# A change to a kernel

A Trainium2 kernel in raw Bass. Each change is traced through the code before it is run; then its result is given, and at the end why.

## The inputs

From the reference program:

~~~python
kernel_name = 'mk_xattn_ffn_d1_seqx_r8_339f2f'
~~~

The reference program's inputs, by name, type and shape:

~~~text
x: float32 [16, 56, 256]
ctx_2048: float32 [16, 1500, 256]
L0_xattn_q_w: float32 [256, 2048]
L0_xattn_q_b: float32 [2048]
L0_xattn_k_w: float32 [256, 2048]
L0_xattn_k_b: float32 [2048]
L0_xattn_v_w: float32 [256, 2048]
L0_xattn_v_b: float32 [2048]
L0_xattn_ki_w: float32 [256, 2048]
L0_xattn_ki_b: float32 [2048]
L0_xattn_vi_w: float32 [256, 2048]
L0_xattn_vi_b: float32 [2048]
L0_xattn_o_w: float32 [2048, 256]
L0_xattn_o_b: float32 [256]
L0_xattn_nq_s: float32 [2048]
L0_xattn_nkt_s: float32 [2048]
L0_xattn_nki_s: float32 [2048]
L0_ffn_router_w: float32 [32, 256]
L0_ffn_expert_bias: float32 [32]
L0_ffn_gate_w: float32 [32, 128, 256]
L0_ffn_up_w: float32 [32, 128, 256]
L0_ffn_down_w: float32 [32, 256, 128]
L0_ffn_shared_gate_w: float32 [128, 256]
L0_ffn_shared_up_w: float32 [128, 256]
L0_ffn_shared_down_w: float32 [256, 128]
~~~

## The kernel

This version passes the check below. Parts that the changes do not touch are left out, as marked.

~~~python
import concourse.bass as bass
from concourse import mybir
from contextlib import ExitStack
F32 = mybir.dt.float32
F32R = mybir.dt.float32r
ACT = mybir.ActivationFunctionType
ALU = mybir.AluOpType
ds = bass.ds
P = 128
B, S, DIM = 16, 56, 256
NC = DIM // P
N = B * S
# ... lines 13 to 15 left out
HS = H * S
HALF = HS // 2
IMG_TILES = -(-N_IMG // P)
TXT_TILES = -(-(L - N_IMG) // P)
TILES = IMG_TILES + TXT_TILES
ROWS = [min(P, N_IMG - P * t) for t in range(IMG_TILES)] + \
       [min(P, L - N_IMG - P * t) for t in range(TXT_TILES)]
LONE = IMG_TILES - 1
# ... lines 24 to 27 left out
TOK = 112
WB = DIM + 2
# ... lines 30 to 32 left out
E, K_TOP, I = 32, 4, 128
ALPHA = 7.0
SMALL = {"qb": 0, "nq": 16, "kb": 32, "nk": 64, "vb": 96, "ob": 128, "end": 130}
# ... lines 36 to 62 left out
def layer_norm(nc, ctx, tag, xT, keep, banks, sem):
    make, sem = sem, lambda n: make(f"{tag}_{n}")
    sums, centred, squared, var, var_eps, rstd, rstd_wide, done = [
        sem(n) for n in ("sums", "centred", "squared", "var", "var_eps", "rstd", "rstd_wide", "done")]
# ... lines 67 to 70 left out
    def tensor(pe, ones, ident, meanwhile=(lambda: None, lambda: None)):
        for half in range(2):
# ... lines 73 to 87 left out
        for i in range(NTOK):
            half, at = divmod(TOK * i, N // 2)
# ... lines 90 to 92 left out
    def vector(dve, meanwhile=(lambda: None, lambda: None)):
        dve.wait_ge(sums, 1)
        for c in range(NC):
            nc.vector.scalar_tensor_tensor(keep(c), wide, -1.0 / DIM, xT[:, c, :].rearrange("p (h n) -> p h n", h=2),
                                           ALU.mult, ALU.add).then_inc(centred, 1)
        meanwhile[0]()
        dve.wait_ge(var, 1)
        nc.vector.tensor_scalar(var_sb[:, :], compact[0:TOK, :], 1.0 / DIM, EPS_LN, ALU.mult, ALU.add)\
# ... lines 101 to 103 left out
        for c in range(NC):
            nc.vector.tensor_tensor(keep(c), keep(c), wide, ALU.mult).then_inc(done, 1)
# ... lines 106 to 113 left out
    return tensor, scalar, vector, pool, done
def build(nc, xT_in, ctx_in, lone_in, qw_in, kw_in, kwb_in, vw_in, small_in, router_in, bias_in, ffn_in, out):
    ctx = ExitStack()
    with ctx:
        def sb(name, shape, dt=F32, stack=ctx):
# ... lines 119 to 125 stand in the diff
        ones = sb("ones", [P, P])
        minus_half = sb("minus_half", [P, 16])
        attn = ExitStack()
        with attn:
            small = sb("small", [P, SMALL["end"]], stack=attn)
# ... lines 131 to 138 left out
            u_stage = sb("u_stage", [P, U_RING, 4, N], stack=attn)
            u_raw = sb("u_raw", [P, 4, HS], stack=attn)
            q_rms_wide = sb("q_rms_wide", [P, N], stack=attn)
            is_safe = sb("is_safe", [1, 1], mybir.dt.int32, attn)
            u_stored = [sem(f"u_stored{i}", attn) for i in range(U_RING)]
            u_dram = nc.dram_tensor("absorbed_queries", [H, P, 4, N], F32, kind="Internal").ap()
# ... lines 145 to 162 left out
def prologue(nc, xT_in, kwb_in, small_in, psum, xT, ident, ones, minus_half, zeros, small, key_scale, bias_high,
             bias_low, v_bias, x_high, x_low, gram_high, gram_low, lin_rows, lin_pick, ones_r, square_w):
    ctx = ExitStack()
    with ctx:
        sb = lambda n, s, dt=F32: ctx.enter_context(nc.sbuf_tensor(n, s, dt))
        spent = []
        def sem(n):
            spent.append(nc.alloc_semaphore(name=n))
            return spent[-1]
# ... lines 172 to 200 left out
        def _(sp):
            sp.dma_start(xT[:, :, :], xT_in).then_inc(x_loaded, 16)
            sp.dma_start(small[:, :], small_in).then_inc(small_loaded, 16)
# ... lines 204 to 208 left out
        def _(gp):
            nc.gpsimd.memset(ident[:, :], 0.0).then_inc(ident_ready, 1)
            nc.gpsimd.memset(ones[:, :], 1.0).then_inc(const_ready, 1)
# ... lines 212 to 221 left out
        def _(pe):
            def gram(heads):
                for h in heads:
                    pe.wait_ge(kw_split, h + 1)
                    for s in range(2):
                        high, low = [x[:, h % 2, s * WB:(s + 1) * WB] for x in (kw_high, kw_low)]
# ... lines 228 to 243 left out
            nc.tensor.matmul(psum[:, 0, 0:2], ones[:, :], bb_cols[:, :], start=True, stop=True).then_inc(cols_wide, 1)
# ... lines 245 to 266 left out
        def _(dve):
            dve.wait_ge(const_ready, 1)
            nc.vector.tensor_copy(ones_r[:, :], ones[:, :])
            nc.vector.tensor_scalar(lin_pick[:, :], ones[:, :], 0.0, None, ALU.mult).then_inc(pick_ready, 1)
            dve.wait_ge(pick_ready, 1)
            for row in (0, 32):
                nc.vector.tensor_copy(lin_pick[row:row + 1, :], ones[row:row + 1, :]).then_inc(pick_ready, 1)
            dve.wait_ge(small_loaded, 16)
            for s in range(2):
                nc.vector.scalar_tensor_tensor(key_scale[:, s, :], nk[:, s, :], float(D) ** -0.5, nq, ALU.mult,
                                               ALU.mult).then_inc(scale_ready, 1)
# ... lines 278 to 281 left out
            nc.vector.tensor_tensor(v_bias[:, :], vb[:, 0, :], vb[:, 1, :], ALU.add).then_inc(scale_ready, 1)
            dve.wait_ge(bias_high_ready, 1)
            nc.vector.tensor_tensor(bias_diagonal[1], bias_cols[:, :, :], bias_diagonal[0].bitcast(F32),
                                    ALU.subtract).then_inc(bias_split, 1)
# ... lines 286 to 289 left out
            def square_weights():
                dve.wait_ge(square_w_zero, 1)
                dve.wait_ge(scale_ready, 2)
                nc.vector.tensor_copy(square_w[:, :, 0], ones[:, 0:H]).then_inc(square_w_ready, 1)
                for h in range(H):
                    nc.vector.tensor_tensor(square_w[:, h, 1 + 2 * h:3 + 2 * h], key_scale[:, :, h], key_scale[:, :, h],
                                            ALU.mult).then_inc(square_w_ready, 1)
            def split(heads):
                for h in heads:
                    dve.wait_ge(kw_high_ready, h + 1)
                    nc.vector.tensor_tensor(kw_low[:, h % 2, :], kw[:, h % KW, :], kw_high[:, h % 2, :].bitcast(F32),
                                            ALU.subtract).then_inc(kw_split, 1)
# ... lines 302 to 311 left out
            nc.vector.tensor_tensor(gram_low[:, :, :, :].rearrange("p s c n -> p (s c) n"),
                                    psum[:, GRAM:GRAM + 4, 0:WB],
                                    gram_high[:, :, :, :].bitcast(F32).rearrange("p s c n -> p (s c) n"),
                                    ALU.subtract).then_inc(gram_split, 1)
# ... lines 316 to 321 left out
            nc.vector.tensor_tensor(lin_low[:, :, 0:DIM], psum[:, 1:3, 0:DIM], lin_rows[:, :, 0:DIM].bitcast(F32),
                                    ALU.subtract).then_inc(lin_ready, 1)
            for s in range(2):
                nc.vector.tensor_tensor(lin_low[:, s, DIM:WB], psum[:, 0, s:s + 1].to_broadcast([P, WB - DIM]),
                                        lin_rows[:, s, DIM:WB].bitcast(F32), ALU.subtract).then_inc(lin_ready, 1)
# ... lines 327 to 329 left out
def project(nc, qw_in, kw_in, psum, ident, minus_half, zeros, small, key_scale, bias_high, bias_low, x_high, x_low,
            square_w, u_dram, beta_dram, u_stage, u_raw, q_rms_wide, is_safe, u_stored, banks_set, first_tiles):
    ctx = ExitStack()
    with ctx:
        sb = lambda n, s, dt=F32: ctx.enter_context(nc.sbuf_tensor(n, s, dt))
        sem = lambda n: ctx.enter_context(nc.semaphore(n))
# ... lines 336 to 373 left out
        def emptied(unit):
            kind = unit[0]
# ... lines 376 to 426 left out
        def sync_stores(sp, s, heads=range(H - U_RING, H)):
# ... lines 428 to 430 left out
        def tensor(pe):
# ... lines 432 to 483 left out
            at = claim(("flip",))
# ... lines 485 to 492 left out
            for half in range(2):
                at = claim(("wide", half))
# ... lines 495 to 502 left out
            at = claim(("flat",))
# ... lines 504 to 572 left out
        def vector(dve):
            V = nc.vector
            def weights_q(h):
                dve.wait_ge(wq_high_ready, h + 1)
                V.tensor_tensor(wq_low[:, h % WRING, :], wq_stage[:, h % LOADS, :],
                                wq_high[:, h % WRING, :].bitcast(F32), ALU.subtract).then_inc(wq_split, 1)
# ... lines 579 to 624 left out
            V.tensor_scalar(q_ms[:, :], sums[:, :, 0], 1.0 / INNER, EPS_RMS, ALU.mult, ALU.add).then_inc(q_ms_ready, 1)
# ... lines 626 to 629 left out
            for step in (1, 2):
                dve.wait_ge(q_rms_ready, 1)
                dve.wait_ge(bound_step, step)
                V.tensor_tensor(bound_sq[:, :], bound_sq[:, :], q_rms[:, :], ALU.mult).then_inc(bound_step, 1)
# ... lines 634 to 644 left out
            V.tensor_tensor(beta[:, :].rearrange("p (h n) -> p h n", h=2), psum[0:2 * H, BETA:BETA + 2, 0:HALF],
                            q_rms_wide[0:2 * H, :].rearrange("p (h n) -> p h n", h=2), ALU.mult).then_inc(beta_ready, 1)
# ... lines 647 to 652 left out
def attend(nc, ctx_in, lone_in, qw_in, kw_in, psum, ident, minus_half, zeros, small, key_scale, bias_high, bias_low, x_high,
# ... lines 654 to 656 left out
    with ctx:
        sb = lambda n, s, dt=F32: ctx.enter_context(nc.sbuf_tensor(n, s, dt))
        spent = []
        def sem(n):
            spent.append(nc.alloc_semaphore(name=n))
            return spent[-1]
# ... lines 663 to 686 left out
        def first_betas(sp, s):
            sp.dma_start(beta_wide[:, s, :].rearrange("p (h q) -> p h q", h=H),
                         beta_rows[s, :, 0:S].partition_broadcast(P)).then_inc(beta_loaded[s], 16)
# ... lines 690 to 711 left out
        def first_low(gp):
            nat = slice(DIM, 2 * DIM)
            for t in range(PREP):
# ... lines 715 to 718 left out
                nc.gpsimd.tensor_tensor(c_twice[:, t, 0:DIM], stage[:, t, nat], c_low[:, t, nat].bitcast(F32),
                                        ALU.add).then_inc(stage_used, 1)
# ... lines 721 to 749 left out
        at = 2 * HS + DIM + 1
# ... lines 751 to 798 left out
        def _(sp):
# ... lines 800 to 804 left out
            def load_rms(it, s, signal):
                sp.dma_start(rms_batch[:, s, :], q_rms_wide[:, ds(S * it, S)]).then_inc(signal, 16)
            def load_u(it, s, signal):
                load_rms(it, s, signal)
                for r in (2 * s, 2 * s + 1):
                    sp.dma_start(u_raw[:, r, :].rearrange("p (h q) -> p h q", h=H),
                                 u_dram[:, :, r, ds(S * it, S)].rearrange("h p q -> p h q")).then_inc(signal, 16)
# ... lines 812 to 814 left out
            def load_beta(it, s):
                sp.dma_start(beta_wide[:, s, :].rearrange("p (h q) -> p h q", h=H),
                             beta_rows[s, :, ds(S * it, S)].partition_broadcast(P)).then_inc(beta_loaded[s], 16)
# ... lines 818 to 954 left out
            with sp.Else():
                for s in range(2):
                    sp.sem_inc(u_loaded[s], 48)
                batches(sp, body_of(True), tail)
        @block.tensor
        def _(pe):
            pe.sem_inc(scores_done, CREDIT["scores_done"])
            pe.sem_inc(av_done, CREDIT["av_done"])
            pe.sem_inc(sum_wide, CREDIT["sum_wide"])
            pe.sem_inc(max_scores, CREDIT["max_scores"])
# ... lines 965 to 1009 left out
            def average(it, u):
# ... lines 1011 to 1015 left out
                first, last_tile = t in (0, IMG_TILES), t in (LONE - 1, TILES - 1)
# ... lines 1017 to 1093 left out
        def _(act):
            act.sem_inc(exp_done, CREDIT["exp_done"])
            act.sem_inc(o_copied, CREDIT["o_copied"])
            act.sem_inc(sum_copied, CREDIT["sum_copied"])
            def copy(out, in_, **kw):
                return nc.scalar.activation(out, in_, ACT.Copy, **kw)
            def prepare(it, t):
# ... lines 1101 to 1105 left out
                copy(c_high[:, k, :], stage[:, st, :]).then_inc(ctx_high, 1)
            def split_u(it, s, half):
# ... lines 1108 to 1111 left out
                copy(u_high[:, 2 * s:2 * s + 2, cols], u_raw[:, 2 * s:2 * s + 2, cols]).then_inc(u_high_ready, 1)
# ... lines 1113 to 1124 left out
            def split_lone(it, half):
                act.wait_ge(lone_summed, 2 * it + half + 1)
                act.wait_ge(scores_done, UNITS * (it - 1) + 2 * LONE + half + 1 + CREDIT["scores_done"])
                copy(lone_high[:, half, :], lone_terms[:, half, :]).then_inc(lone_high_ready, 1)
            def copy_o(it, half):
                act.wait_ge(av_done, AVERAGES * it + averaged(UNITS - 2 + half) + CREDIT["av_done"])
                act.wait_ge(o_stored[TEXT], 32 * it + CREDIT["o_stored"])
                copy(o_raw[:, 2:4, cols_of(half)], psum[:, O + 2 * half:O + 2 * half + 2, 0:HALF]).then_inc(o_copied, 1)
            def copy_sum(it, s, half):
# ... lines 1134 to 1136 left out
                copy(sum_row[0:1, 2 * s + half, :], psum[0:1, GRAM, 0:HALF]).then_inc(sum_copied, 1)
# ... lines 1138 to 1169 left out
            def maxima(it):
                act.wait_ge(max_u_scaled, 2 * (it + 1))
                copy(u_high[:, :, :], u_raw[:, :, :]).then_inc(max_u_high, 1)
                for t in range(TILES):
                    act.wait_ge(max_loaded, 16 * (TILES * it + t + 1))
                    act.wait_ge(max_scores, TILES * it + t + CREDIT["max_scores"])
                    copy(c_high[:, MAX_SLOT, :], stage[:, MAX_SLOT, :]).then_inc(max_high, 1)
# ... lines 1177 to 1183 left out
        def _(dve):
            dve.sem_inc(probs_split, CREDIT["probs_split"])
            dve.sem_inc(sum_added, CREDIT["sum_added"])
            dve.sem_inc(sum_split, CREDIT["sum_split"])
            dve.sem_inc(recip_ready, CREDIT["recip_ready"])
            dve.sem_inc(norm_summed, CREDIT["norm_summed"])
            dve.sem_inc(max_tile_done, CREDIT["max_tile_done"])
# ... lines 1191 to 1229 left out
            def add(it, u):
# ... lines 1231 to 1249 left out
            def terms_of_lone(it, half):
# ... lines 1251 to 1256 left out
                nc.vector.scalar_tensor_tensor(terms, u_raw[:, 1, cols_of(half)], lone_keys[:, ds(NC * it + 1, 1)],
                                               terms, ALU.mult, ALU.add).then_inc(lone_summed, 1)
# ... lines 1259 to 1300 left out
            def maxima(it):
# ... lines 1302 to 1307 left out
                for t in range(TILES):
# ... lines 1309 to 1313 left out
                    nc.vector.tensor_tensor(max_twice[:, 0:DIM], stage[:, MAX_SLOT, nat],
                                            c_low[:, MAX_SLOT, nat].bitcast(F32), ALU.add).then_inc(max_terms, 1)
                    dve.wait_ge(max_terms, T + 1)
                    dve.wait_ge(max_scores, T + 1 + CREDIT["max_scores"])
                    nc.vector.tensor_tensor_reduce(out=junk[:, :], in0=psum[:, GRAM, 0:DIM + 1], in1=max_twice,
                                                   scale=1.0 / INNER, scalar=EPS_RMS, op0=ALU.mult,
                                                   op1=ALU.add, accum_out=max_ms[:, one]).then_inc(max_summed, 1)
# ... lines 1321 to 1336 left out
                    dve.sem_inc(max_tile_done, 1)
                dve.wait_ge(max_summed, TILES * (it + 1))
                nc.vector.tensor_tensor(max_inverse, max_ms, max_root, ALU.mult).then_inc(max_steps, 1)
# ... lines 1340 to 1349 left out
                nc.vector.tensor_scalar(negative, max_cols, -1.0, None, ALU.mult).then_inc(max_found, 1)
# ... lines 1351 to 1368 left out
        def _(gp):
            gp.sem_inc(stage_used, CREDIT["stage_used"])
            gp.sem_inc(o_scaled, CREDIT["o_scaled"])
            gp.sem_inc(lone_split, CREDIT["lone_split"])
# ... lines 1373 to 1381 left out
            def twice(it, t):
# ... lines 1383 to 1386 left out
                if t == LONE:
                    nc.gpsimd.tensor_tensor(lone_row[:, :], stage[:, st, 0:DIM]
                                            .rearrange("p (c n) -> p c n", c=NC)[:, :, 0],
                                            zeros[:, :].to_broadcast([P, NC]), ALU.add).then_inc(lone_copied, 1)
                nat = slice(DIM, 2 * DIM)
                nc.gpsimd.tensor_tensor(c_twice[:, slot(t, TWICE_RING), 0:DIM], stage[:, st, nat],
                                        c_low[:, k, nat].bitcast(F32), ALU.add).then_inc(stage_used, 1)
            def scale_rows(s, heads, rms):
                at = u_raw[:, 2 * s:2 * s + 2, heads.start * S:heads.stop * S].rearrange("p r (h q) -> p r h q", q=S)
                wide = rms.unsqueeze(1).unsqueeze(1).to_broadcast([P, 2, heads.stop - heads.start, S])
                return nc.gpsimd.tensor_tensor(at, at, wide, ALU.mult)
            def scale_u(it, s, half):
                if half == 0:
                    gp.wait_ge(u_loaded[s], 48 * (it + 1))
                scale_rows(s, slice(8 * half, 8 * half + 8), rms_batch[:, s, :]).then_inc(u_scaled, 1)
            def scale_first(s, half):
                gp.wait_ge(u_loaded[s], 48)
                scale_rows(s, slice(8 * half, 8 * half + 8), q_rms_wide[:, 0:S]).then_inc(u_scaled, 1)
            def first_rows(heads, n):
                at = slice(heads.start * S, heads.stop * S)
                raw, high, low = [x[:, 0:2, at] for x in (u_raw, u_high, u_low)]
                scale_rows(IMAGE, heads, q_rms_wide[:, 0:S]).then_inc(first_split, 1)
                gp.wait_ge(first_split, n + 1)
                nc.gpsimd.tensor_copy(high, raw).then_inc(first_split, 1)
                gp.wait_ge(first_split, n + 2)
                nc.gpsimd.tensor_tensor(low, raw, high.bitcast(F32), ALU.subtract).then_inc(first_split, 1)
# ... lines 1413 to 1418 left out
            def split_lone(it, half):
                gp.wait_ge(lone_high_ready, 2 * it + half + 1)
                nc.gpsimd.tensor_tensor(lone_low[:, half, :], lone_terms[:, half, :], lone_high[:, half, :].bitcast(F32),
                                        ALU.subtract).then_inc(lone_split, 1)
            def scale_o(it, s, half):
# ... lines 1424 to 1430 left out
                at = o_raw[:, 2 * s:2 * s + 2, cols]
                nc.gpsimd.tensor_tensor(at, at, recip_wide[:, s, cols].unsqueeze(1).to_broadcast([P, 2, HALF]),
                                        ALU.mult).then_inc(o_scaled, 1)
# ... lines 1434 to 1465 left out
            def maxima(it):
                gp.wait_ge(max_u_loaded, 16 * 8 * (it + 1))
                for s in range(2):
                    scale_rows(s, slice(0, H), rms_batch[:, s, :]).then_inc(max_u_scaled, 1)
# ... lines 1470 to 1482 left out
            gp.sem_inc(u_scaled, 2)
            gp.sem_inc(u_high_ready, 2)
            gp.sem_inc(u_split, 2)
# ... lines 1486 to 1494 left out
def outputs(nc, vw_in, psum, xT, zeros, small, v_bias, o_dram, spent):
    ctx = ExitStack()
    with ctx:
        sb = lambda n, s, dt=F32: ctx.enter_context(nc.sbuf_tensor(n, s, dt))
        sem = lambda n: ctx.enter_context(nc.semaphore(n))
        LOADS, RING, OW_RING, VCOLS, WCOLS = 4, 2, 3, 3 * DIM, 2 * DIM
# ... lines 1501 to 1594 left out
        def _(dve):
# ... lines 1596 to 1601 left out
            def average(n):
                dve.wait_ge(o_high_ready, n + 1)
                V.tensor_tensor(o_low[:, n % RING, :, :], o_stage[:, n % LOADS, :, :],
                                o_high[:, n % RING, :, :].bitcast(F32), ALU.subtract).then_inc(o_split, 1)
            def take(n):
                h = n // 2
                dve.wait_ge(v_high_ready, n + 1)
                V.scalar_tensor_tensor(v_low[:, n % RING, :], psum[:, V_BANK + n % 4, 0:HALF], v_bias[:, h:h + 1],
                                       v_high[:, n % RING, :].bitcast(F32), ALU.add, ALU.subtract).then_inc(v_split, 1)
# ... lines 1611 to 1620 left out
            for half in range(2):
                dve.wait_ge(y_done, 2 * (H - 1) + half + 1)
                for c in range(NC):
                    at = xT[:, c, half * HALF:(half + 1) * HALF]
                    V.scalar_tensor_tensor(at, psum[:, Y + 2 * half + c, 0:HALF],
                                           small[:, SMALL["ob"] + c:SMALL["ob"] + c + 1], at, ALU.add, ALU.add)\
# ... lines 1627 to 1629 left out
        def _(gp):
            nc.clear_and_free_semaphores(spent)
            for h in range(H):
                gp.wait_ge(vw_high_ready, h + 1)
                nc.gpsimd.tensor_tensor(vw_low[:, h % RING, :], v_stage[:, h % LOADS, 0:WCOLS],
                                        vw_high[:, h % RING, :].bitcast(F32), ALU.subtract)
                gp.wait_ge(ow_high_ready, h + 1)
                nc.gpsimd.tensor_tensor(ow_low[:, h % OW_RING, :], v_stage[:, h % LOADS, WCOLS:VCOLS],
                                        ow_high[:, h % OW_RING, :].bitcast(F32), ALU.subtract).then_inc(w_split, 1)
def experts(nc, router_in, bias_in, ffn_in, out, probs_dram, psum, xT, ident, ones, minus_half):
    ctx = ExitStack()
    with ctx:
        sb = lambda n, s, dt=F32: ctx.enter_context(nc.sbuf_tensor(n, s, dt))
        sem = lambda n: ctx.enter_context(nc.semaphore(n))
        RT = N // P
# ... lines 1645 to 1650 stand in the diff
        e_bias = sb("e_bias", [P, E])
        logit, absolute, u, w, lnw, big, small, mask, score = [
            sb(n, [P, RT, E]) for n in ("logit", "absolute", "exp_abs", "one_plus", "ln_one_plus", "log1p_big",
                                        "log1p_small", "mask", "score")]
        ranked, picked = sb("ranked", [P, RT, E + 4]), sb("picked", [P, RT, E + 4])
# ... lines 1656 to 1662 stand in the diff
        gate, gated, scaled_gate, up, h = [sb(n, [P, 2, N // 2]) for n in ("gate", "gated", "scaled_gate", "up", "h")]
        h_high, h_low = sb("h_high", [P, 2, N // 2], F32R), sb("h_low", [P, 2, N // 2], F32R)
        HN = N // 2
        DOWN, GATE_UP = 0, 4
        router_loaded, x_high_ready, x_split = (
            sem("router_loaded"), sem("ffn_x_high_ready"), sem("ffn_x_split"))
        logits_done, chain, act_chain = sem("logits_done"), sem("router_chain"), sem("router_act")
# ... lines 1670 to 1676 stand in the diff
                             "h_high_ready", "h_split", "down_done")]
        out_ready = sem("out_ready")
        ln_pe, ln_act, ln_dve, ln_pool, ln_done = layer_norm(
            nc, ctx, "ln2", xT, lambda c: xn[:, c, :].rearrange("p (h n) -> p h n", h=2), psum[:, 0:3, :], sem)
        block = ctx.enter_context(nc.Block())
        def triples(eng, body):
            body(0, True)
            with eng.Fori(1, (E + 1) // RING) as k:
                body(k, False)
        @block.sync
        def _(sp):
            def load_weights(e, i):
                sp.wait_ge(w_split, e - RING + 1 + credit["w_split"])
                sp.dma_start(w_stage[:, i, :], ffn_in[ds(e, 1), :, :].rearrange("a p n -> p (a n)"))\
# ... lines 1691 to 1702 stand in the diff
            def body(k, first):
# ... lines 1704 to 1710 stand in the diff
                sp.wait_ge(out_ready, c + 1)
                sp.dma_start(out[:, c, :], xT[:, c, :]).then_inc(out_stored, 16)
# ... lines 1713 to 1727 stand in the diff
            triples(gp, body)
        @block.tensor
        def _(pe):
            pe.sem_inc(down_done, credit["down_done"])
            def three(out, high, low, rhigh, rlow, start, stop):
                nc.tensor.matmul(out, high, rhigh, start=start, stop=False)
                nc.tensor.matmul(out, high, rlow, start=False, stop=False)
                return nc.tensor.matmul(out, low, rhigh, start=False, stop=stop)
            ln_pe(pe, ones, ident)
            pe.wait_ge(router_loaded, 32)
            pe.wait_ge(ln_done, NC)
            for i in range(RT):
                for c in range(NC):
                    last = nc.tensor.matmul(psum[:, 3, i * E:(i + 1) * E], xn[:, c, i * P:(i + 1) * P],
# ... lines 1742 to 1744 left out
            def gate_up(k, j):
                i, half, v = j // 2, j % 2, 2 * RING * k + j
                if half == 0:
                    pe.wait_ge(w_split, RING * k + i + 1 + credit["w_split"])
                pe.wait_ge(up_clipped, v - 1 + credit["clipped"])
                for m in range(2):
                    for c in range(NC):
                        cols = slice(m * DIM + c * P, m * DIM + (c + 1) * P)
                        r = slice(half * HN, (half + 1) * HN)
                        last = three(psum[:, GATE_UP + 2 * half + m, 0:HN], w_high[:, i, cols], w_low[:, i, cols],
                                     x_high[:, c, r], x_low[:, c, r], c == 0, c == NC - 1)
# ... lines 1756 to 1786 stand in the diff
                down((E + 1) // RING - 1, j, False, True)
        @block.scalar
        def _(act):
            copy = lambda out, in_: nc.scalar.activation(out, in_, ACT.Copy)
            def split(e, i, k_loads):
                act.wait_ge(w_loaded[i], 16 * k_loads)
                act.wait_ge(down_done, 2 * (e - RING + 1) + credit["down_done"])
                copy(w_high[:, i, :], w_stage[:, i, :]).then_inc(w_high_ready, 1)
            ln_act(act)
            split(0, 0, 1)
            for c in range(NC):
                act.wait_ge(ln_done, c + 1)
                copy(x_high[:, c, :], xn[:, c, :]).then_inc(x_high_ready, 1)
            act.wait_ge(chain, 2)
            nc.scalar.activation(u[:, :, :], absolute[:, :, :], ACT.Exp, scale=-1.0).then_inc(act_chain, 1)
            act.wait_ge(chain, 3)
            nc.scalar.activation(lnw[:, :, :], w[:, :, :], ACT.Ln).then_inc(act_chain, 1)
            act.wait_ge(chain, SOFTPLUS_STEPS)
            nc.scalar.activation(score[:, :, :], big[:, :, :], ACT.Sqrt).then_inc(act_chain, 1)
            def silu(v, half):
# ... lines 1807 to 1827 stand in the diff
            high(2 * (E + 1) - 1, 1)
# ... lines 1829 to 1848 stand in the diff
                V.tensor_tensor(x_low[:, c, :], xn[:, c, :], x_high[:, c, :].bitcast(F32), ALU.subtract)\
                    .then_inc(x_split, 1)
            steps = [0]
            def link(ins):
                steps[0] += 1
                ins.then_inc(chain, 1)
                dve.wait_ge(chain, steps[0])
            dve.wait_ge(logits_done, 1)
            link(V.tensor_copy(logit[:, :, :], psum[:, 3, 0:RT * E].rearrange("p (t e) -> p t e", t=RT)))
            link(V.scalar_tensor_tensor(absolute[:, :, :], logit[:, :, :], -1.0, logit[:, :, :], ALU.mult, ALU.max))
            dve.wait_ge(act_chain, 1)
            link(V.tensor_scalar(w[:, :, :], u[:, :, :], 1.0, None, ALU.add))
# ... lines 1861 to 1886 stand in the diff
            link(V.memset(top[:, :, K_TOP:8], -1e30))
            for t in range(RT):
                V.match_replace(picked[:, t, :], top[:, t, :], ranked[:, t, :], -3e38)
            link(V.memset(mask[:, :, :], 0.0))
            link(V.tensor_tensor(mask[:, :, :], picked[:, :, 0:E], ranked[:, :, 0:E], ALU.is_lt))
            link(V.tensor_tensor(score[:, :, :], score[:, :, :], mask[:, :, :], ALU.mult))
            link(V.tensor_reduce(p_sum[:, :], score[:, :, :], mybir.AxisListType.X, ALU.add))
            link(V.tensor_scalar(p_sum[:, :], p_sum[:, :], 1e-20, None, ALU.add))
            link(V.reciprocal(p_rec[:, :], p_sum[:, :]))
            link(V.tensor_tensor(probs[:, :, :], score[:, :, :], p_rec[:, :].unsqueeze(2).to_broadcast([P, RT, E]),
                                 ALU.mult))
            assert steps[0] == ROUTER_STEPS - 2, steps
            split(1, 1)
# ... lines 1900 to 1906 stand in the diff
                V.tensor_tensor(h[:, half, :], up[:, half, :], scaled_gate[:, half, :], ALU.mult).then_inc(h_ready, 1)
            def low(v, half):
                dve.wait_ge(h_high_ready, v + 1)
                V.tensor_tensor(h_low[:, half, :], h[:, half, :], h_high[:, half, :].bitcast(F32), ALU.subtract)\
                    .then_inc(h_split, 1)
            def body(k, first):
                for j in range(2 * RING):
                    v = 2 * RING * k + j
# ... lines 1915 to 1924 stand in the diff
            multiply(v, 1)
            low(v, 1)
            dve.wait_ge(down_done, 2 * (E + 1) + credit["down_done"])
            for c in range(NC):
# ... lines 1929 to 1936 stand in the diff
    x = np.asarray(a["x"]).reshape(N, DIM)
    context = np.asarray(a["ctx_2048"])
    tiles = np.zeros((B, TILES, P, DIM), np.float32)
    start = 0
    for t, n in enumerate(ROWS):
# ... lines 1942 to 1949 left out
    f = {k[len("L0_ffn_"):]: np.asarray(v) for k, v in a.items() if k.startswith("L0_ffn_")}
    by_head = lambda w: w.reshape(NC, P, H, D).transpose(2, 1, 0, 3).reshape(H, P, DIM)
    flipped = lambda w: w.reshape(DIM, H, D).transpose(1, 2, 0)
    row = lambda v: v.reshape(H, D).T
    small = np.concatenate([row(g["q_b"]), row(g["nq_s"]), row(g["ki_b"]), row(g["k_b"]), row(g["nki_s"]),
# ... lines 1955 to 1962 stand in the diff
        "xT": chunks(x.T), "ctx": packed,
        "lone": context[:, N_IMG - 1].reshape(B, NC, P).transpose(2, 0, 1).reshape(P, B * NC), "qw": by_head(g["q_w"]),
        "kw": np.concatenate([flipped(g["ki_w"]), flipped(g["k_w"])], axis=2),
        "kwb": np.concatenate([x for w, b in (("ki_w", "ki_b"), ("k_w", "k_b"))
                               for x in (flipped(g[w]), g[b].reshape(H, D, 1), g[b].reshape(H, D, 1))], axis=2),
        "vw": np.concatenate([by_head(g["vi_w"]), by_head(g["v_w"]), g["o_w"].reshape(H, D, DIM)], axis=2),
        "small": small, "router": chunks(f["router_w"].T), "bias": f["expert_bias"][None], "ffn": ffn,
    }
def kernel(**inputs):
# ... lines 1972 to 1976 left out
    args = [nc.dram_tensor(k, v.shape, mybir.dt.from_np(v.dtype), kind="ExternalInput").ap()
            for k, v in arrays.items()]
    out = nc.dram_tensor("outT", (P, NC, N), F32, kind="ExternalOutput").ap()
# ... lines 1980 to 1982 left out
~~~

## The check

Each version is built for the chip and then run in the instruction-level simulator with its race detector on. The run must end, and the outputs must be finite and agree with the reference within bounds. A version can fail by a data race, a semaphore race, a deadlock, NaN or inf, wrong values, a read of memory that it has not written, or a refusal by the build. The simulator fills memory that was never written with NaN and refuses most reads of bytes that still belong to an earlier tile.

## Change 1, to the kernel above

~~~diff
--- before.py
+++ after.py
@@ -119,7 +119,7 @@
             return stack.enter_context(nc.sbuf_tensor(name, shape, dt))
         def sem(name, stack=ctx):
             return stack.enter_context(nc.semaphore(name))
-        probs_dram = nc.dram_tensor("probs_by_expert", [E + 1, N], F32, kind="Internal").ap()
+        probs_dram = nc.dram_tensor("probs_by_expert", [E, N], F32, kind="Internal").ap()
         psum = ctx.enter_context(nc.psum_tensor("psum", [P, 8, 512], F32))
         xT = sb("xT", [P, NC, N])
         ident = sb("ident", [P, P])
@@ -1645,6 +1645,7 @@
         RING = 3
         WCOLS = 3 * DIM
         credit = {"w_split": RING, "scaled": 2 * RING, "down_done": 2 * RING, "h_split": 2, "clipped": 2}
+        SHARED = 2
         xn = sb("ffn_xn", [P, NC, N])
         x_high, x_low = sb("ffn_x_high", [P, NC, N], F32R), sb("ffn_x_low", [P, NC, N], F32R)
         router = sb("router", [P, NC, E])
@@ -1656,7 +1657,7 @@
         top = sb("top", [P, RT, 8])
         p_sum, p_rec = sb("chosen_sum", [P, RT]), sb("chosen_rec", [P, RT])
         probs = sb("router_probs", [P, RT, E])
-        probs_T = sb("probs_T", [E + 1, N])
+        probs_T = sb("probs_T", [E, N])
         w_stage = sb("e_stage", [P, RING, WCOLS])
         w_high, w_low = sb("e_high", [P, RING, WCOLS], F32R), sb("e_low", [P, RING, WCOLS], F32R)
         p_wide = sb("p_wide", [P, RING, N])
@@ -1670,7 +1671,7 @@
         flipped, probs_stored, out_stored = sem("flipped"), sem("probs_stored"), sem("out_stored")
         w_loaded = [sem(f"e_loaded{i}") for i in range(RING)]
         p_loaded = [sem(f"p_loaded{i}") for i in range(RING)]
-        p_first, p_first_copied = sem("p_first"), sem("p_first_copied")
+        shared_ready, shared_split = sem("shared_ready"), sem("shared_split")
         w_high_ready, w_split = sem("e_high_ready"), sem("e_split")
         gate_up_done, gate_clipped, up_clipped, silu_done, scaled, h_ready, h_high_ready, h_split, down_done = [
             sem(n) for n in ("gate_up_done", "gate_clipped", "up_clipped", "silu_done", "gate_scaled", "h_ready",
@@ -1691,12 +1692,13 @@
                     .then_inc(w_loaded[i], 16)
             def load_probs(e, i):
                 sp.wait_ge(scaled, 2 * (e - RING + 1) + credit["scaled"])
-                sp.dma_start(p_wide[:, i, :], probs_dram[ds(e, 1), :].partition_broadcast(P))\
+                sp.dma_start(p_wide[:, i, :], probs_dram[ds(e - 1, 1), :].partition_broadcast(P))\
                     .then_inc(p_loaded[i], 16)
             sp.dma_start(router[:, :, :], router_in).then_inc(router_loaded, 16)
             sp.dma_start(e_bias[:, :], bias_in.partition_broadcast(P)).then_inc(router_loaded, 16)
             load_weights(0, 0)
             load_weights(1, 1)
+            load_weights(2, 2)
             sp.wait_ge(chain, ROUTER_STEPS)
             sp.dma_start(probs_dram, probs_T[:, :]).then_inc(probs_stored, 16)
             sp.wait_ge(probs_stored, 16)
@@ -1704,7 +1706,8 @@
                 for i in range(RING):
                     if not (first and i == 0):
                         load_probs(RING * k + i, i)
-                    load_weights(RING * k + i + 2, (i + 2) % RING)
+                    if not (first and i == 0):
+                        load_weights(RING * k + i + 2, (i + 2) % RING)
             triples(sp, body)
             sp.wait_ge(w_loaded[(E + 2) % RING], 16 * ((E + 2) // RING + 1))
             for c in range(NC):
@@ -1713,15 +1716,23 @@
             sp.wait_ge(out_stored, 16 * NC)
         @block.gpsimd
         def _(gp):
-            gp.sem_inc(scaled, credit["scaled"])
+            gp.sem_inc(scaled, credit["scaled"] + SHARED)
             ln_pool(gp, minus_half)
+            for half in range(SHARED):
+                gp.wait_ge(silu_done, half + 1)
+                gp.wait_ge(up_clipped, half + 1 + credit["clipped"])
+                nc.gpsimd.tensor_tensor(h[:, half, :], up[:, half, :], gated[:, half, :], ALU.mult)\
+                    .then_inc(shared_ready, 1)
+            for half in range(SHARED):
+                gp.wait_ge(h_high_ready, half + 1)
+                nc.gpsimd.tensor_tensor(h_low[:, half, :], h[:, half, :], h_high[:, half, :].bitcast(F32), ALU.subtract)\
+                    .then_inc(shared_split, 1)
             def body(k, first):
                 for j in range(2 * RING):
                     i, half, v = j // 2, j % 2, 2 * RING * k + j
-                    if first and i == 0:
-                        gp.wait_ge(p_first_copied, half + 1)
-                    else:
-                        gp.wait_ge(p_loaded[i], 16 * (k + 1 - int(i == 0)))
+                    if first and j < SHARED:
+                        continue
+                    gp.wait_ge(p_loaded[i], 16 * (k + 1 - int(i == 0)))
                     gp.wait_ge(silu_done, v + 1)
                     nc.gpsimd.tensor_tensor(scaled_gate[:, half, :], gated[:, half, :],
                                             p_wide[:, i, half * HN:(half + 1) * HN], ALU.mult).then_inc(scaled, 1)
@@ -1756,31 +1767,38 @@
                 last.then_inc(gate_up_done, 1)
             def down(k, j, start, stop):
                 i, half, v = j // 2, j % 2, 2 * RING * k + j
-                pe.wait_ge(h_split, v + 1 + credit["h_split"])
+                if start and j < SHARED:
+                    pe.wait_ge(shared_split, j + 1)
+                else:
+                    pe.wait_ge(h_split, v + 1 + credit["h_split"])
                 for c in range(NC):
                     cols = slice(2 * DIM + c * P, 2 * DIM + (c + 1) * P)
                     last = three(psum[:, DOWN + 2 * half + c, 0:HN], w_high[:, i, cols], w_low[:, i, cols],
                                  h_high[:, half, :], h_low[:, half, :], start, stop)
                 last.then_inc(down_done, 1)
-            for j in range(2):
+            for j in range(3):
                 gate_up(0, j)
             pe.wait_ge(chain, ROUTER_STEPS - 2)
             for i in range(RT):
                 last = nc.tensor.transpose(psum[0:E, i // 4, (i % 4) * P:(i % 4 + 1) * P], probs[:, i, :],
                                            ident[:, :])
             last.then_inc(flipped, 1)
+            gate_up(0, 3)
             pe.wait_ge(chain, ROUTER_STEPS)
-            for half in range(2):
-                nc.tensor.matmul(psum[:, 2 + half, 0:HN], ones[0:1, :], probs_T[0:1, half * HN:(half + 1) * HN],
-                                 start=True, stop=True).then_inc(p_first, 1)
-            pe.wait_ge(p_first_copied, 2)
+            for j in range(SHARED):
+                down(0, j, True, False)
+            for j in range(4, 2 * RING):
+                gate_up(0, j)
+            for j in range(SHARED, 2 * RING - 2):
+                down(0, j, False, False)
             def body(k, first):
+                if first:
+                    return
                 for j in range(2 * RING):
-                    if not (first and j < 2):
-                        gate_up(k, j)
+                    gate_up(k, j)
                     if j >= 2:
-                        down(k, j - 2, first and j < 4, False)
-                    elif not first:
+                        down(k, j - 2, False, False)
+                    else:
                         down(k - 1, 2 * RING - 2 + j, False, False)
             triples(pe, body)
             for j in (4, 5):
@@ -1807,21 +1825,19 @@
                 act.wait_ge(gate_clipped, v + 1)
                 act.wait_ge(scaled, v - 1 + credit["scaled"])
                 nc.scalar.activation(gated[:, half, :], gate[:, half, :], ACT.Silu).then_inc(silu_done, 1)
-            def high(v, half):
-                act.wait_ge(h_ready, v + 1)
+            def high(v, half, wait_shared=False):
+                if wait_shared:
+                    act.wait_ge(shared_ready, half + 1)
+                else:
+                    act.wait_ge(h_ready, v + 1)
                 act.wait_ge(down_done, v - 1 + credit["down_done"])
                 copy(h_high[:, half, :], h[:, half, :]).then_inc(h_high_ready, 1)
             def body(k, first):
                 for j in range(2 * RING):
                     v = 2 * RING * k + j
                     silu(v, j % 2)
-                    if first and j == 1:
-                        for half in range(2):
-                            act.wait_ge(p_first, half + 1)
-                            copy(p_wide[:, 0, half * HN:(half + 1) * HN], psum[:, 2 + half, 0:HN])\
-                                .then_inc(p_first_copied, 1)
                     if not (first and j == 0):
-                        high(v - 1, (j - 1) % 2)
+                        high(v - 1, (j - 1) % 2, first and j - 1 < SHARED)
                     if j % 2 == 0:
                         split(RING * k + j // 2 + 1, (j // 2 + 1) % RING, k + 1 + (j // 2 + 1) // RING)
             triples(act, body)
@@ -1829,20 +1845,22 @@
         @block.vector
         def _(dve):
             dve.sem_inc(w_split, credit["w_split"])
-            dve.sem_inc(h_split, credit["h_split"])
+            dve.sem_inc(h_split, credit["h_split"] + SHARED)
+            dve.sem_inc(h_ready, SHARED)
             dve.sem_inc(up_clipped, credit["clipped"])
             V = nc.vector
             def split(e, i):
                 dve.wait_ge(w_high_ready, e + 1)
                 V.tensor_tensor(w_low[:, i, :], w_stage[:, i, :], w_high[:, i, :].bitcast(F32), ALU.subtract)\
                     .then_inc(w_split, 1)
-            def clip(v, half):
+            def clip(v, half, after_shared=False):
                 dve.wait_ge(gate_up_done, v + 1)
+                if after_shared:
+                    dve.wait_ge(shared_ready, half + 1)
                 V.tensor_scalar(gate[:, half, :], psum[:, GATE_UP + 2 * half, 0:HN], ALPHA, -ALPHA, ALU.min, ALU.max)\
                     .then_inc(gate_clipped, 1)
                 V.tensor_scalar(up[:, half, :], psum[:, GATE_UP + 2 * half + 1, 0:HN], ALPHA, -ALPHA, ALU.min,
                                 ALU.max).then_inc(up_clipped, 1)
-            V.memset(probs_T[E:E + 1, :], 1.0)
             ln_dve(dve, (lambda: split(0, 0), lambda: None))
             for c in range(NC):
                 dve.wait_ge(x_high_ready, c + 1)
@@ -1861,26 +1879,23 @@
             link(V.tensor_scalar(big[:, :, :], w[:, :, :], -1.0, 1e-30, ALU.add, ALU.max))
             link(V.reciprocal(mask[:, :, :], big[:, :, :]))
             link(V.tensor_tensor(big[:, :, :], mask[:, :, :], u[:, :, :], ALU.mult))
+            link(V.tensor_scalar(small[:, :, :], u[:, :, :], 1 / 5, None, ALU.mult))
+            for term in (-1 / 4, 1 / 3, -1 / 2, 1.0):
+                link(V.scalar_tensor_tensor(small[:, :, :], small[:, :, :], term, u[:, :, :], ALU.add, ALU.mult))
             dve.wait_ge(act_chain, 2)
             link(V.tensor_tensor(big[:, :, :], big[:, :, :], lnw[:, :, :], ALU.mult))
-            link(V.tensor_scalar(small[:, :, :], u[:, :, :], 1 / 5, -1 / 4, ALU.mult, ALU.add))
-            for term in (1 / 3, -1 / 2, 1.0):
-                link(V.tensor_tensor(small[:, :, :], small[:, :, :], u[:, :, :], ALU.mult))
-                link(V.tensor_scalar(small[:, :, :], small[:, :, :], term, None, ALU.add))
-            link(V.tensor_tensor(small[:, :, :], small[:, :, :], u[:, :, :], ALU.mult))
-            link(V.tensor_scalar(mask[:, :, :], u[:, :, :], 1 / 64, None, ALU.is_lt))
             link(V.tensor_tensor(small[:, :, :], small[:, :, :], big[:, :, :], ALU.subtract))
-            link(V.tensor_tensor(small[:, :, :], small[:, :, :], mask[:, :, :], ALU.mult))
+            link(V.scalar_tensor_tensor(small[:, :, :], u[:, :, :], 1 / 64, small[:, :, :], ALU.is_lt, ALU.mult))
             link(V.tensor_tensor(small[:, :, :], small[:, :, :], big[:, :, :], ALU.add))
             link(V.scalar_tensor_tensor(big[:, :, :], logit[:, :, :], 0.0, small[:, :, :], ALU.max, ALU.add))
             assert steps[0] == SOFTPLUS_STEPS, steps
             link(V.memset(ranked[:, :, E:E + 4], -1e30))
+            clip(0, 0)
             dve.wait_ge(router_loaded, 32)
             dve.wait_ge(act_chain, 3)
             link(V.tensor_tensor(ranked[:, :, 0:E], score[:, :, :], e_bias[:, :].unsqueeze(1).to_broadcast([P, RT, E]),
                                  ALU.add))
-            for j in range(2):
-                clip(j, j)
+            clip(1, 1)
             for t in range(RT):
                 V.max(top[:, t, :], ranked[:, t, 0:E])
             link(V.memset(small[:, :, :], 0.0))
@@ -1900,7 +1915,9 @@
             dve.wait_ge(flipped, 1)
             link(V.tensor_copy(probs_T[0:E, 0:4 * P], psum[0:E, 0, 0:4 * P]))
             link(V.tensor_copy(probs_T[0:E, 4 * P:N], psum[0:E, 1, 0:N - 4 * P]))
-            def multiply(v, half):
+            def multiply(v, half, after_shared=False):
+                if after_shared:
+                    dve.wait_ge(shared_split, half + 1)
                 dve.wait_ge(scaled, v + 1 + credit["scaled"])
                 dve.wait_ge(up_clipped, v + 1 + credit["clipped"])
                 dve.wait_ge(h_split, v - 1 + credit["h_split"])
@@ -1915,10 +1932,9 @@
                     if j % 2 == 1 and not (first and j == 1):
                         split(RING * k + j // 2 + 1, (j // 2 + 1) % RING)
                     if not (first and j < 2):
-                        clip(v, j % 2)
-                    if not (first and j == 0):
-                        multiply(v - 1, (j - 1) % 2)
-                    if not (first and j == 0):
+                        clip(v, j % 2, first and SHARED <= j < 2 * SHARED)
+                    if not (first and j - 1 < SHARED):
+                        multiply(v - 1, (j - 1) % 2, first and j - 1 < 2 * SHARED)
                         low(v - 1, (j - 1) % 2)
             triples(dve, body)
             v = 2 * (E + 1) - 1
@@ -1929,8 +1945,8 @@
                 at = xT[:, c, :].rearrange("p (h n) -> p h n", h=2)
                 acc = psum[:, DOWN:DOWN + 4, 0:HN].rearrange("p (h c) n -> p h c n", h=2)[:, :, c, :]
                 V.tensor_tensor(at, at, acc, ALU.add).then_inc(out_ready, 1)
-SOFTPLUS_STEPS = 20
-ROUTER_STEPS = 33
+SOFTPLUS_STEPS = 16
+ROUTER_STEPS = 29
 def _layouts(a):
     import numpy as np
     chunks = lambda w: w.reshape(NC, P, -1).transpose(1, 0, 2)
@@ -1955,8 +1971,8 @@
                             row(g["nkt_s"]), row(g["vi_b"]), row(g["v_b"]), g["o_b"].reshape(NC, P).T], axis=1)
     up_T = lambda w: w.reshape(-1, I, NC, P).transpose(0, 3, 2, 1).reshape(-1, P, DIM)
     ffn = np.zeros((E + 3, P, 3 * DIM), np.float32)
-    for at, gate, up, down in ((slice(0, E), f["gate_w"], f["up_w"], f["down_w"]),
-                               (slice(E, E + 1), f["shared_gate_w"][None], f["shared_up_w"][None],
+    for at, gate, up, down in ((slice(1, E + 1), f["gate_w"], f["up_w"], f["down_w"]),
+                               (slice(0, 1), f["shared_gate_w"][None], f["shared_up_w"][None],
                                 f["shared_down_w"][None])):
         ffn[at] = np.concatenate([up_T(gate), up_T(up), down.transpose(0, 2, 1)], axis=2)
     return {
~~~

### Trace

1. Hunks in order.
- `probs_dram` and `probs_T` shrink to E = 32 rows.
- `SHARED = 2`; `shared_ready`, `shared_split` replace `p_first`, `p_first_copied`.
- Sync: probability row becomes `e - 1`; `load_weights(2, 2)` moves ahead of the router wait.
- Pool: `scaled` starts at 8; Pool forms `h` and `h_low` for v = 0, 1 and skips those v in the body.
- PE: `gate_up(0, 2)` and `(0, 3)` go around the transposes, then downs 0, 1, gate_ups 4, 5, downs 2, 3; the first body call is empty.
- ACT: `high` waits on `shared_ready` for v = 0, 1; the PSUM copies into `p_wide` go.
- DVE: `h_split` starts at 4, `h_ready` at 2; `clip` and `multiply` gain waits; the ones row goes; softplus is rewritten; `clip(0, 0)` and `clip(1, 1)` separate.
- Constants are 16 and 29; the shared expert is packed at index 0.

2. Does the step count agree? The old series used 1+6+1+1+1+1+1 = 12 links, from the first `small` to its final add, leaving out the `big` times `lnw` link. The new one uses 1+4+1+1+1 = 8. So 20-4 = 16 and 33-4 = 29. From 16 to the second assert: ranked memset, ranked add, small memset, top memset, mask memset, is_lt, score, reduce, add, reciprocal, probs = 11, giving 27 = 29-2. The two copies of `probs_T` reach 29. The asserts hold.

3. Is the series the same function? `small = u/5`, then (small + term)*u for -1/4, 1/3, -1/2, 1 gives u - u²/2 + u³/3 - u⁴/4 + u⁵/5. The select is (u < 1/64)*(small - big), then plus big, as before. `mask` now only holds the reciprocal before the mask memset and `is_lt` rewrite it. Each link waits on `chain`, and `u` is covered by `dve.wait_ge(act_chain, 1)`. ACT's waits at 2 and 3 still name `absolute` and `w`; `big` is complete at 16.

4. Expert and row indices. `ffn[0]` is shared and 1..32 are routed. `probs_dram[ds(e - 1, 1)]` for e = 1 is row 0, for e = 3k at k = 1 row 2, for e = 32 row 31: inside 32 rows. The shared part used weight 1 from the ones row; now `h = up * gated`, the same value. Nothing reads row E of `probs_T` any more.

5. Weight loads. e = 2 waits `w_split >= 3`, met by the credit, and slot 2 is empty. The first body then loads 3 (needs 4, split 0) and 4 (needs 5, split 1). Each e is loaded once; slot 1 gets 1, 4, ..., 34, twelve loads, matching 16*12.

6. Probability loads. Slot 0 gets its first load at e = 3, waiting `scaled >= 8`, prepaid; expert 0 never reads it. Pool at k = 1, i = 0 waits 16*1: right. Slot 1 at e = 4 waits 10 = 8 + v2 + v3, both of its readers.

7. `gated` reuse: `silu(2)` waits `scaled >= 7`, prepaid, so that wait protects nothing. Can it overwrite `gated[0]` while Pool multiplies? ACT's j = 1 runs `high(0)`, which waits `shared_ready >= 1`, before j = 2's `silu(2)`. `silu(3)` follows `high(1)`, which waits 2. `silu(4)` needs 9, Pool's v2. Protected.

8. `gate` and `up` reuse: `clip(2)` with `first and SHARED <= j < 2 * SHARED` waits `shared_ready >= 1`, which implies silu 0 is done and `up[0]` is read; `clip(3)` waits 2. `clip(4)` follows `multiply(2)`, which waited `scaled >= 9`, hence silu 2. The reads are finished.

9. `h` reuse: `multiply(2)` waits `shared_split >= 1`, so Pool and ACT have both read `h[0]`; `multiply(3)` waits 2. `multiply(4)` waits `h_split >= 5` = 4 + low(2). `low(2)` waits `h_high_ready >= 3`, and `high(2)` needs `down_done >= 7`, so `down(0, 0)` has read `h_low[0]`. ACT's `h_ready` wait for v = 2 is 3 = 2 + multiply(2).

10. Pool's new inputs: `gated[half]` behind `silu_done`, `up[half]` behind `up_clipped >= half + 3`, `h_high` behind `h_high_ready`. All are SBUF, and the F32R subtraction form already appears on Pool in the kernel, in `split_lone`.

11. PSUM. Transposes use banks 0 and 1, down banks 0 to 3, gate_up 4 to 7. `down(0, 0)` with start=True comes after `chain >= 29`, when both transpose banks have been copied; logits in bank 3 were copied at link 1. Banks per down are 0, 1 for half 0 and 2, 3 for half 1; each bank holds one group, started once (v = 0 or 1), and all later calls pass False. The old code also started v = 0, 1 only. `gate_up(0, 2)` needs `up_clipped >= 3`, `gate_up(0, 3)` needs 4, so each bank pair is drained first.

12. Can the early order hang? PE's `gate_up(0, 2)` needs `w_split >= 5`, DVE `split(1, 1)`, placed after link 27. That needs `w_high_ready >= 2`: ACT `silu(0)` then `split(1)`. `silu(0)` needs `clip(0, 0)`, which needs only `gate_up(0, 0)`. DVE never waits for `gate_up(0, 2)` before `split(1, 1)`; the `flipped` wait comes later. No cycle up to the transposes.

13. After them: PE does `gate_up(0, 3)` (clip 1 done), waits chain 29, then `down(0, 0)` on `shared_split`. Count 2 of it needs `high(1)`, behind `silu(2)`, behind `clip(2)`, which needs `gate_up_done >= 3`: already issued. DVE `split(2)` needs ACT's after `high(1)`, with `down_done >= 6` prepaid. `gate_up(0, 4)` needs `w_split` 6 and `up_clipped` 5; `gate_up(0, 5)` needs 6, `clip(3)`, whose `gate_up_done >= 4` is met. `down(0, 2)` needs `h_split >= 5`, low(2), whose chain is p_loaded[1], silu 2, multiply(2), high(2) with down_done 7. `down(0, 3)` needs 6; DVE's preceding `clip(4)` needs `gate_up_done` 5, already produced. It drains.

14. Trip k = 1: `gate_up(1, 0)` needs `w_split >= 7`, split(3), whose ACT half waits `down_done >= 8`, downs 0 and 1; `up_clipped >= 7` is clip(4). `down(0, 4)` then needs `h_split >= 7`, low(4), and `high(4)` needs `down_done >= 9`, down(0, 2). A middle trip interleaves gate_up(k, j) with down of v - 2 as the old code did. The last trip k = 10 leaves v = 64, 65 to the tail. Each down runs once, in v order, so `down_done` counts stay meaningful.

15. Removed copies took `p_first` waits with them on PE, ACT and Pool; no printed wait on those names remains. Semaphore count is unchanged and SBUF does not grow. The wait on `x_split` presumably lies in left-out lines, which the diff leaves alone. The Trainium skill does not say how the builder bounds the register expression `e - 1`; with k from 1 its value is at least 2.

16. Weighing: no fault found in ordering, counts or values. The riskiest new access is `silu(2)` overwriting `gated[0]` under a prepaid `scaled`; it is closed by `act.wait_ge(shared_ready, half + 1)` in `high(0)`. Next is `multiply(2)` into `h[0]`, closed by `dve.wait_ge(shared_split, half + 1)`. The forecast is a pass.

Verdict before the run: it passes the check (chance of passing: 88 in 100).

### Result

The version passed the check. It also gave the right result on a Trainium2 chip.

## Why change 1 passed

A near version failed with a data race:

~~~text
RaceCondition: Single-core race (core 0)
WRITE(up) without proper synchronization with prior op READ(up) which is Pool instruction #923, but this WRITE is only synchronized with Pool instructions through #922.
Prior Instruction I-11516 :  PL TensorTensor wait:S[up_clipped]>=3 out=[dt.float32@h_set:[[896, 128], [1, 448]]] in=[dt.float32@up_set:[[896, 128], [1, 448]], dt.float32@gated_set:[[896, 128], [1, 448]]] op=AluOpType.mult  update:S[shared_ready]++1
[cut]
~~~

From that version to this one:

~~~diff
--- before.py
+++ after.py
@@ -1854,6 +1854,8 @@
                 V.tensor_tensor(w_low[:, i, :], w_stage[:, i, :], w_high[:, i, :].bitcast(F32), ALU.subtract)\
                     .then_inc(w_split, 1)
-            def clip(v, half):
+            def clip(v, half, after_shared=False):
                 dve.wait_ge(gate_up_done, v + 1)
+                if after_shared:
+                    dve.wait_ge(shared_ready, half + 1)
                 V.tensor_scalar(gate[:, half, :], psum[:, GATE_UP + 2 * half, 0:HN], ALPHA, -ALPHA, ALU.min, ALU.max)\
                     .then_inc(gate_clipped, 1)
@@ -1931,5 +1933,5 @@
                         split(RING * k + j // 2 + 1, (j // 2 + 1) % RING)
                     if not (first and j < 2):
-                        clip(v, j % 2)
+                        clip(v, j % 2, first and SHARED <= j < 2 * SHARED)
                     if not (first and j - 1 < SHARED):
                         multiply(v - 1, (j - 1) % 2, first and j - 1 < 2 * SHARED)
~~~

The weak point is the reuse of `up[0]`. Before the change, DVE itself read `up[0]` in `multiply(0)`, ahead of `clip(2)` on its in-order queue. The change moves that read to Pool: `nc.gpsimd.tensor_tensor(h[:, half, :], up[:, half, :], gated[:, half, :], ALU.mult)`. DVE's remaining wait in `clip(2)`, `gate_up_done >= 3`, says nothing of Pool, because `gate_up(0, 2)` needs only `up_clipped >= 3`, which is met by `clip(0)`, and `w_split >= 5`, which is met by DVE's `split(1, 1)` behind ACT's split; neither waits for Pool's product. `dve.wait_ge(shared_ready, half + 1)`, reached for `first and SHARED <= j < 2 * SHARED`, closes the gap.

The near version lacks exactly this. Its message names the read, Pool #923, which waits `S[up_clipped]>=3` and increments `shared_ready`; that is the half 0 product. The message does not print the write; it is likely the second instruction of `clip(2)`. `clip(3)` is already ordered by the code: the preceding `split(2)` waits for ACT's split, which follows `high(1)` and its `shared_ready >= 2`. `gate[0]` is covered too: `split(1, 1)` waits for ACT's split behind `silu(0)`.

The deciding rule comes from the message and the architecture page: engines run independently, so a read on another engine needs a semaphore before the overwrite.

The trace in hindsight. The forecast was right. Step 8 decided it: it names the `clip(2)` wait on `shared_ready >= 1` and says that `up[0]` has then been read, which is the wait the near version lacks. Step 16 ranks `silu(2)` and `multiply(2)` as riskiest and leaves `clip(2)` out, though the near run failed there. Recounted: steps 16 and 29, credits 8, 4 and 2, `w_split` 5, 6 and 7, `h_split` 5, 6 and 7, `down_done` 7, 8 and 9, and twelve loads. Step 15 rested on left-out lines for `x_split` and left the builder's bounds for `e - 1` open; the result settles that the build accepts that expression and that the run ends.

To carry over. When the last read of a reused buffer moves from the engine that overwrites it to another engine, check that the first overwrite is ordered behind the new reader, by a wait on a semaphore the new reader increments or through other engines' waits, since prepaid credits may hide the gap.
